# A change to a kernel

A Trainium2 kernel in raw Bass. Each change is traced through the code before it is run; then its result is given, and at the end why.

## The reference

~~~python
import numpy as np
import jax
import jax.numpy as jnp
def _softmax(x, axis=-1):
    return jax.nn.softmax(x, axis=axis)
def _gelu(x):
    return jax.nn.gelu(x, approximate=True)
def _silu(x):
    return jax.nn.silu(x)
def _sigmoid(x):
    return jax.nn.sigmoid(x)
def _layernorm(x, axis=-1, eps=1e-05):
    m = jnp.mean(x, axis=axis, keepdims=True)
    v = jnp.var(x, axis=axis, keepdims=True)
    return (x - m) / jnp.sqrt(v + eps)
def _scatter_add(tgt, idx, src, axis=0):
    return tgt.at[idx].add(src)
def _segment_sum(src, seg, n):
    return jax.ops.segment_sum(src, seg, n)
kernel_name = 'mk_adj_resnorm_d1_adj_r2_8ff179'
def setup_inputs(seed: int=0):
    np.random.seed(seed)
    _w = jnp.asarray
    def _rec_inputs():
        import jax
        import jax.numpy as jnp
        _gk = jax.random.key(seed)
        x = -0.000929 + 1 * jax.random.normal(jax.random.fold_in(_gk, 1), (8, 2048, 64), jnp.float32)
        _w = (1.0 + jnp.arange(2048, dtype=jnp.float32)) ** (-0.5)
        _w = _w / _w.mean()
        _pij = jnp.clip(0.00390625 * _w[:, None] * _w[None, :], 0.0, 1.0)
        _a = jax.random.uniform(jax.random.fold_in(_gk, 2), (8, 2048, 2048)) < _pij
        _a = jnp.logical_or(_a, jnp.eye(2048, dtype=bool))
        _af = _a.astype(jnp.float32)
        _af = _af * jax.random.uniform(jax.random.fold_in(_gk, 3), (8, 2048, 2048), jnp.float32, 0.05, 1)
        adj = _af
        return (x, adj)
    x, adj = _rec_inputs()
    def _L0_gnn_setup():
        import jax, jax.numpy as jnp
        import numpy as np
        B, N, C, R = (4, 2048, 64, 16)
        EPS = 1e-12
        key = jax.random.key(seed)
        k_x, k_w, k_u = jax.random.split(key, 3)
        x = jax.random.normal(k_x, (B, N, C), dtype=jnp.float32)
        W = jax.random.uniform(k_w, (B, N, N), dtype=jnp.float32)
        U = 0.01 * jax.random.normal(k_u, (N, R), dtype=jnp.float32)
        w_scale = jnp.asarray(1.0, dtype=jnp.float32)
        return {'x': x, 'W': W, 'U': U, 'w_scale': w_scale}
    _L0_gnn_all = _L0_gnn_setup()
    _L0_gnn_in = {k: v for k, v in _L0_gnn_all.items() if k in ('U', 'w_scale')}
    del _L0_gnn_all
    return {'x': x, 'adj': adj, 'L0_gnn_U': _L0_gnn_in['U'], 'L0_gnn_w_scale': _L0_gnn_in['w_scale']}
def reference(x, adj, L0_gnn_U, L0_gnn_w_scale):
    import jax
    import jax.numpy as jnp
    def _L0_gnn_ref(x, W, U, w_scale):
        import jax, jax.numpy as jnp
        import numpy as np
        B, N, C, R = (4, 2048, 64, 16)
        EPS = 1e-12
        Ws = 0.5 * (W + jnp.swapaxes(W, -1, -2))
        A = jax.nn.sigmoid(U @ U.T)
        K = Ws * A[None, :, :]
        deg = jnp.maximum(K.sum(axis=-1), EPS)
        d = jax.lax.rsqrt(deg)
        K = K * d[:, :, None] * d[:, None, :]
        return w_scale * jnp.einsum('bnm,bmc->bnc', K, x)
    x = _layernorm(x + _L0_gnn_ref(x, adj, L0_gnn_U, L0_gnn_w_scale), axis=-1)
    return x
_drawn_inputs = setup_inputs
def setup_inputs(seed=0):
    import zlib
    import numpy as np
    out = dict(_drawn_inputs(seed))
    spreads = {}
    factors = {'L0_gnn_U': 64.0}
    for name, (base, spread) in spreads.items():
        noise = np.random.default_rng([zlib.crc32(name.encode()), seed]).standard_normal(out[name].shape)
        drawn = base * np.exp(spread * noise) if base else spread * noise
        out[name] = jnp.asarray(drawn.astype(out[name].dtype))
    for name, factor in factors.items():
        out[name] = (out[name] * factor).astype(out[name].dtype)
    return out
~~~

## The kernel

This version passes the check below.

~~~python
from contextlib import ExitStack
import numpy as np
import concourse.bass as bass
from concourse import mybir
ALU = mybir.AluOpType
ACT = mybir.ActivationFunctionType
F32 = mybir.dt.float32
F32R = mybir.dt.float32r
AX_X = mybir.AxisListType.X
P = 128
G = 4
UW = G * P
DEG_EPS = 1e-12
LN_EPS = 1e-5
STEPS = [(1, 0), (1, 1), (0, 0), (2, 0), (3, 1), (3, 0), (2, 1), (3, 2), (2, 2), (3, 3)]
HALF0_STEP = 6
LOADS = [u for i, j in STEPS for u in (((i, j), (j, i)) if i != j else ((i, j),))]
PAIRS = [((1, 0), (0, 1)), ((0, 0), (1, 1)), ((0, 2), (0, 3)), ((1, 2), (1, 3)),
         ((2, 0), (3, 1)), ((3, 0), (2, 1)), ((3, 2), (2, 3)), ((2, 2), (3, 3))]
PAIR_OF = {u: q for q, pair in enumerate(PAIRS) for u in pair}
def lower_width(step, r):
    i, j = STEPS[step]
    return UW if i != j else P * (r + 1)
def upper_rows(step):
    return G if STEPS[step][0] != STEPS[step][1] else G - 1
LOWER = [(s, r) for s in range(len(STEPS)) for r in range(G)]
UPPER = [(s, r) for s in range(len(STEPS)) for r in range(upper_rows(s))]
NL, NU, NQ = len(LOWER), len(UPPER), len(PAIRS)
UPPERS_TO = [sum(upper_rows(t) for t in range(s + 1)) for s in range(len(STEPS))]
A_AT = [sum(lower_width(*g) for g in LOWER[:n]) for n in range(NL + 1)]
CARRIED = range(4, NQ)
CARRIED_PARTS = [4, 4, 3, 3, 2]
OWN_PARTS = {8: 4, 9: 4, 10: 8}
YT_STEP = 5
Y_COPY_STEP = 4
def kernel_body(nc, x, adj, u, w_scale, out):
    B, N, C = x.shape
    R = u.shape[1]
    NC = N // P
    NU_SIDE = N // UW
    assert N == NU_SIDE * UW and 2 * C == P and 4 * R <= P and NU_SIDE == 4
    with ExitStack() as ctx:
        def sb(name, shape, dt=F32, scope=ctx):
            return scope.enter_context(nc.sbuf_tensor(name, shape, dt))
        def sem(name):
            return ctx.enter_context(nc.semaphore(name))
        with ExitStack() as early:
            ut_a = sb("ut_a", [P, N], F32R, early)
            ut_b = sb("ut_b", [P, N], F32R, early)
            stack_a = sb("stack_a", [P, NC, P], F32, early)
            stack_b = sb("stack_b", [P, NC, P], F32, early)
        place = [(2, 2), (3, 3), (3, 2), (2, 3)]
        place += [n for n in LOADS if n not in place]
        K = {n: sb(f"k_{n[0]}{n[1]}", [P, G, UW]) for n in place}
        A = sb("gate", [P, A_AT[NL]])
        xt = sb("xt", [P, NC, C])
        z = sb("z", [P, NC, C])
        h = sb("h", [P, NC, C])
        y_sb = sb("y_sb", [P, 2, UW])
        ident = sb("ident", [P, P])
        deg_parts = sb("deg_parts", [P, NC, 5])
        deg = sb("deg", [P, NC])
        d = sb("d", [P, NC])
        f = sb("f", [P, NC])
        minus_half = sb("minus_half", [P, NC])
        mean = sb("mean", [P, NC])
        var = sb("var", [P, NC])
        rstd = sb("rstd", [P, NC])
        ws = sb("ws", [P, 1])
        u_sb = h[:, :, :].rearrange("p n c -> p (n c)")[:, 0:NC * R].rearrange("p (n r) -> p n r", n=NC)
        tw = ctx.enter_context(nc.psum_tensor("tw", [P, 2, UW], F32))
        kt = ctx.enter_context(nc.psum_tensor("kt", [P, 2, UW], F32))
        yp = ctx.enter_context(nc.psum_tensor("yp", [P, 2, UW], F32))
        yt = ctx.enter_context(nc.psum_tensor("yt", [P, 2, UW], F32))
        loaded = {n: sem(f"loaded_{n[0]}{n[1]}") for n in LOADS}
        u_loaded, ws_loaded, x_loaded, out_stored = sem("u_loaded"), sem("ws_loaded"), sem("x_loaded"), sem("out_stored")
        const_ready, ident_ready = sem("const_ready"), sem("ident_ready")
        high_ready, stack_ready = sem("high_ready"), sem("stack_ready")
        ut_done, ut_copied = sem("ut_done"), sem("ut_copied")
        uu_done, gate_ready = sem("uu_done"), sem("gate_ready")
        tw_done, sum_done, lower_done = sem("tw_done"), sem("sum_done"), sem("lower_done")
        kt_done, upper_done = sem("kt_done"), sem("upper_done")
        deg_summed, deg_ready, d_ready, z_ready = sem("deg_summed"), sem("deg_ready"), sem("d_ready"), sem("z_ready")
        prod_done, y_copied, yt_done = sem("prod_done"), sem("y_copied"), sem("yt_done")
        f_ready, y_scaled, h_ready = sem("f_ready"), sem("y_scaled"), sem("h_ready")
        h_summed, mean_ready, centered, squared = sem("h_summed"), sem("mean_ready"), sem("centered"), sem("squared")
        sq_summed, var_ready, rstd_ready, normed = sem("sq_summed"), sem("var_ready"), sem("rstd_ready"), sem("normed")
        first_unit = {m: min(q for q, pair in enumerate(PAIRS) for n in pair if n[1] == m) for m in range(NU_SIDE)}
        last_unit = {m: max(q for q, pair in enumerate(PAIRS) for n in pair if n[1] == m) for m in range(NU_SIDE)}
        def rows_of(t, b):
            return t[b, :, :].rearrange("(n p) c -> p n c", p=P)
        def per_row(v, n0, n1):
            return v[:, n0:n1].unsqueeze(2).broadcast_to([P, n1 - n0, C])
        block = ctx.enter_context(nc.Block())
        @block.sync
        def _(sp):
            def load_unit(b, n):
                i, j = n
                src = adj[b, i * UW:(i + 1) * UW, j * UW:(j + 1) * UW].rearrange("(g p) m -> p g m", p=P)
                sp.dma_start(K[n][:, :, :], src).then_inc(loaded[n], 16)
            sp.dma_start(u_sb, u.rearrange("(n p) r -> p n r", p=P)).then_inc(u_loaded, 16)
            for n in LOADS:
                if n in ((3, 2), (2, 3)):
                    sp.wait_ge(ut_done, 8)
                if n in ((2, 2), (3, 3)):
                    sp.wait_ge(uu_done, NL)
                load_unit(0, n)
            with sp.Fori(1, B) as b:
                passed = -1
                for n in LOADS:
                    if PAIR_OF[n] > passed:
                        passed = PAIR_OF[n]
                        sp.wait_ge(prod_done, b * NQ + (passed + 1 - NQ))
                    load_unit(b, n)
                sp.wait_ge(normed, b)
                sp.dma_start(rows_of(out, b - 1), h[:, :, :]).then_inc(out_stored, 16)
            sp.wait_ge(normed, B)
            sp.dma_start(rows_of(out, B - 1), h[:, :, :]).then_inc(out_stored, 16)
            sp.wait_ge(out_stored, 16 * B)
        @block.gpsimd
        def _(pool):
            nc.gpsimd.memset(ident[:, :], 0.0).then_inc(const_ready, 1)
            pool.wait_ge(const_ready, 1)
            nc.gpsimd.affine_select(out=ident[:, :], in_=ident[:, :], compare_op=ALU.not_equal, fill=1.0,
                                    base=0, pattern=[[-1, P]], channel_multiplier=1).then_inc(ident_ready, 1)
            nc.gpsimd.memset(minus_half[:, :], -0.5).then_inc(const_ready, 1)
            pool.wait_ge(const_ready, 2)
            def norm(b):
                pool.wait_ge(y_scaled, 2 * b + 2)
                nc.gpsimd.tensor_tensor(h[:, :, :], h[:, :, :], xt[:, :, :], ALU.add).then_inc(h_ready, 1)
                pool.wait_ge(mean_ready, b + 1)
                nc.gpsimd.tensor_tensor(h[:, :, :], h[:, :, :], per_row(mean, 0, NC),
                                        ALU.add).then_inc(centered, 1)
                pool.wait_ge(var_ready, b + 1)
                nc.gpsimd.tensor_tensor(rstd[:, :], var[:, :], minus_half[:, :], ALU.pow).then_inc(rstd_ready, 1)
                pool.wait_ge(rstd_ready, b + 1)
                nc.gpsimd.tensor_tensor(h[:, :, :], h[:, :, :], per_row(rstd, 0, NC),
                                        ALU.mult).then_inc(normed, 1)
            def degrees(b, half):
                pool.wait_ge(deg_ready, 2 * b + half + 1)
                s = slice(8 * half, 8 * half + 8)
                nc.gpsimd.tensor_tensor(d[:, s], deg[:, s], minus_half[:, s], ALU.pow).then_inc(d_ready, 1)
            degrees(0, 0)
            degrees(0, 1)
            with pool.Fori(1, B) as b:
                norm(b - 1)
                degrees(b, 0)
                degrees(b, 1)
            norm(B - 1)
        @block.tensor
        def _(pe):
            def transpose_adjacency(b, s, r, first):
                i, j = STEPS[s]
                g = s * G + r
                if r == 0:
                    pe.wait_ge(loaded[(j, i)], b * 16 + 16)
                if not (first and g < 2):
                    pe.wait_ge(sum_done, b * NL + (g - 1))
                for c in range(lower_width(s, r) // P):
                    t = pe.transpose(tw[:, g % 2, c * P:(c + 1) * P], K[(j, i)][:, c, r * P:(r + 1) * P],
                                     ident[:, :])
                t.then_inc(tw_done, 1)
            def transpose_rows(b, s, r, first):
                i, j = STEPS[s]
                g = UPPER.index((s, r))
                if r == 0:
                    pe.wait_ge(lower_done, b * NL + G * (s + 1))
                if not (first and g < 2):
                    pe.wait_ge(upper_done, b * NU + (g - 1))
                chunks = range(G) if i != j else range(r + 1, G)
                for k, c in enumerate(chunks):
                    t = pe.transpose(kt[:, g % 2, k * P:(k + 1) * P], K[(i, j)][:, c, r * P:(r + 1) * P],
                                     ident[:, :])
                t.then_inc(kt_done, 1)
            def product(b, q, c, first=False):
                if c == 0:
                    half = max(n[0] for n in PAIRS[q]) // 2
                    if q in (0, 4):
                        pe.wait_ge(z_ready, 2 * b + half + 1)
                    if q == 0 and not first:
                        pe.wait_ge(y_copied, 2 * b)
                for n, m in PAIRS[q]:
                    at = (m % 2) * C
                    t = pe.matmul(yp[at:at + C, m // 2, :], z[:, n * G + c, :], K[(n, m)][:, c, :],
                                  start=(q == first_unit[m] and c == 0), stop=(q == last_unit[m] and c == G - 1))
                if c == G - 1:
                    t.then_inc(prod_done, 1)
            def transpose_y(b, first):
                for k in range(2):
                    pe.wait_ge(y_copied, 2 * b + (k + 1))
                    if k == 0 and not first:
                        pe.wait_ge(y_scaled, 2 * b)
                    for c in range(G):
                        t = pe.transpose(yt[:, k, c * P:(c + 1) * P], y_sb[:, k, c * P:(c + 1) * P], ident[:, :])
                    t.then_inc(yt_done, 1)
            def outer_product(g):
                s, r = LOWER[g]
                i, j = STEPS[s]
                if g >= 2:
                    pe.wait_ge(gate_ready, g - 1)
                w = lower_width(s, r)
                pe.matmul(yt[:, g % 2, 0:w], ut_a[:, (i * G + r) * P:(i * G + r + 1) * P],
                          ut_b[:, j * UW:j * UW + w], start=True, stop=True).then_inc(uu_done, 1)
            def steps(b, first):
                carried = [(q, c) for q in CARRIED for c in range(G)]
                own = [(q, c) for q in range(NQ) if q not in CARRIED for c in range(G)]
                for s in range(len(STEPS) + 1):
                    parts = []
                    if s < len(CARRIED_PARTS) and not first:
                        parts = [(b - 1, *p) for p in carried[:CARRIED_PARTS[s]]]
                        carried = carried[CARRIED_PARTS[s]:]
                    elif s in OWN_PARTS:
                        parts = [(b, *p) for p in own[:OWN_PARTS[s]]]
                        own = own[OWN_PARTS[s]:]
                    if first and s < 8:
                        for g in range(5 * s, 5 * s + 5):
                            outer_product(g)
                    if s == YT_STEP and not first:
                        transpose_y(b - 1, False)
                    ups = upper_rows(s - 1) if s else 0
                    for r in range(G + 1):
                        if r < G and s < len(STEPS):
                            transpose_adjacency(b, s, r, first)
                        for part in parts[r * len(parts) // G:(r + 1) * len(parts) // G]:
                            product(*part, first=first)
                        if s and 1 <= r <= ups:
                            transpose_rows(b, s - 1, r - 1, first)
            pe.wait_ge(ident_ready, 1)
            for k, (src, dst) in enumerate([(stack_a, yp), (stack_a, yt), (stack_b, tw), (stack_b, kt)]):
                if k % 2 == 0:
                    pe.wait_ge(stack_ready, k // 2 + 1)
                for n in range(8):
                    t = pe.transpose(dst[:, n // G, (n % G) * P:(n % G + 1) * P], src[:, 8 * (k % 2) + n, :],
                                     ident[:, :])
                    if n % G == G - 1:
                        t.then_inc(ut_done, 1)
            pe.wait_ge(ut_copied, 8)
            steps(0, True)
            with pe.Fori(1, B) as b:
                steps(b, False)
            for q in CARRIED:
                for c in range(G):
                    product(B - 1, q, c)
            transpose_y(B - 1, False)
        @block.scalar
        def _(act):
            def gate_row(g):
                w = lower_width(*LOWER[g])
                act.wait_ge(uu_done, g + 1)
                nc.scalar.activation(A[:, A_AT[g]:A_AT[g] + w], yt[:, g % 2, 0:w],
                                     ACT.Sigmoid).then_inc(gate_ready, 1)
            def upper_row(b, s, r):
                i, j = STEPS[s]
                g = UPPER.index((s, r))
                c0, part = (0, i) if i != j else (P * (r + 1), 4)
                n = j * G + r
                act.wait_ge(kt_done, b * NU + (g + 1))
                nc.scalar.activation(K[(j, i)][:, r, c0:UW], kt[:, g % 2, 0:UW - c0], ACT.Copy,
                                     accum_out=deg_parts[:, n, part:part + 1]).then_inc(upper_done, 1)
            def copy_y(b):
                act.wait_ge(prod_done, b * NQ + NQ)
                for k in range(2):
                    nc.scalar.activation(y_sb[:, k, :], yp[:, k, :], ACT.Copy).then_inc(y_copied, 1)
            def square(b):
                act.wait_ge(centered, b + 1)
                nc.scalar.activation(y_sb[:, :, :].rearrange("p k w -> p (k w)"),
                                     h[:, :, :].rearrange("p n c -> p (n c)"), ACT.Square).then_inc(squared, 1)
            def load_x(b):
                act.dma_start(xt[:, :, :], rows_of(x, b)).then_inc(x_loaded, 16)
            def steps(b, first):
                for s in range(len(STEPS) + 1):
                    if first and s < 8:
                        for g in range(5 * s, 5 * s + 5):
                            gate_row(g)
                    for r in range(upper_rows(s - 1) if s else 0):
                        upper_row(b, s - 1, r)
                    if first:
                        continue
                    if s == Y_COPY_STEP:
                        act.wait_ge(sq_summed, b - 1) if False else None
                        copy_y(b - 1)
                    if s == 6:
                        act.wait_ge(h_ready, b)
                        load_x(b)
                    if s == 7:
                        square(b - 1)
            act.dma_start(ws[:, :], w_scale.partition_broadcast(P)).then_inc(ws_loaded, 16)
            load_x(0)
            act.wait_ge(ut_done, 8)
            for k in range(4):
                src = (tw, kt)[k // 2]
                nc.scalar.activation(ut_b[:, k * UW:(k + 1) * UW], src[:, k % 2, :], ACT.Copy).then_inc(ut_copied, 1)
            steps(0, True)
            with act.Fori(1, B) as b:
                steps(b, False)
            copy_y(B - 1)
            square(B - 1)
        @block.vector
        def _(dve):
            def add_row(b, g):
                s, r = LOWER[g]
                w = lower_width(s, r)
                row = K[STEPS[s]][:, r, 0:w]
                if r == 0:
                    dve.wait_ge(loaded[STEPS[s]], b * 16 + 16)
                dve.wait_ge(tw_done, b * NL + (g + 1))
                nc.vector.tensor_tensor(row, tw[:, g % 2, 0:w], row, ALU.add).then_inc(sum_done, 1)
            def gate_product(b, g, first):
                s, r = LOWER[g]
                i, j = STEPS[s]
                w = lower_width(s, r)
                row = K[(i, j)][:, r, 0:w]
                if first:
                    dve.wait_ge(gate_ready, g + 1)
                dve.wait_ge(sum_done, b * NL + (g + 1))
                nc.vector.tensor_tensor_reduce(row, row, A[:, A_AT[g]:A_AT[g] + w], 1.0, 0.0, ALU.mult, ALU.add,
                                               deg_parts[:, i * G + r, j:j + 1]).then_inc(lower_done, 1)
            def make_z(b, half, first):
                n0, n1 = 8 * half, 8 * half + 8
                top = len(STEPS) - 1 if half else HALF0_STEP
                dve.wait_ge(lower_done, b * NL + G * (top + 1))
                dve.wait_ge(upper_done, b * NU + UPPERS_TO[top])
                nc.vector.tensor_reduce(deg[:, n0:n1], deg_parts[:, n0:n1, :], AX_X, ALU.add).then_inc(deg_summed, 1)
                dve.wait_ge(deg_summed, 2 * b + (half + 1))
                nc.vector.tensor_scalar(deg[:, n0:n1], deg[:, n0:n1], 0.5, DEG_EPS, ALU.mult,
                                        ALU.max).then_inc(deg_ready, 1)
                dve.wait_ge(d_ready, 2 * b + (half + 1))
                dve.wait_ge(x_loaded, b * 16 + 16)
                if not first:
                    dve.wait_ge(prod_done, b * NQ)
                nc.vector.tensor_tensor(z[:, n0:n1, :], xt[:, n0:n1, :], per_row(d, n0, n1),
                                        ALU.mult).then_inc(z_ready, 1)
            def scale_y(b, first):
                nc.vector.tensor_scalar(f[:, :], d[:, :], ws[:, 0:1], 0.5, ALU.mult, ALU.mult).then_inc(f_ready, 1)
                dve.wait_ge(f_ready, b + 1)
                if not first:
                    dve.wait_ge(out_stored, b * 16)
                for k in range(2):
                    dve.wait_ge(yt_done, 2 * b + (k + 1))
                    src = yt[:, k, :].rearrange("p (c half e) -> p half c e", c=G, half=2)
                    fk = f[:, 8 * k:8 * k + 8].rearrange("p (half c) -> p half c", half=2).unsqueeze(3)
                    dst = h[:, 8 * k:8 * k + 8, :].rearrange("p (half c) e -> p half c e", half=2)
                    nc.vector.tensor_tensor(dst, src, fk.broadcast_to([P, 2, G, C]),
                                            ALU.mult).then_inc(y_scaled, 1)
            def row_mean(b):
                dve.wait_ge(h_ready, b + 1)
                nc.vector.tensor_reduce(mean[:, :], h[:, :, :], AX_X, ALU.add).then_inc(h_summed, 1)
                dve.wait_ge(h_summed, b + 1)
                nc.vector.tensor_scalar(mean[:, :], mean[:, :], -1.0 / C, None, ALU.mult).then_inc(mean_ready, 1)
            def row_var(b):
                dve.wait_ge(squared, b + 1)
                nc.vector.tensor_reduce(var[:, :], y_sb[:, :, :].rearrange("p k (n c) -> p (k n) c", c=C), AX_X,
                                        ALU.add).then_inc(sq_summed, 1)
                dve.wait_ge(sq_summed, b + 1)
                nc.vector.tensor_scalar(var[:, :], var[:, :], 1.0 / C, LN_EPS, ALU.mult,
                                        ALU.add).then_inc(var_ready, 1)
            def steps(b, first):
                for g in range(NL + 1):
                    if g < NL:
                        add_row(b, g)
                    if g:
                        gate_product(b, g - 1, first)
                    if g == G * 6 and not first:
                        scale_y(b - 1, False)
                    if g == G * 7 and not first:
                        row_mean(b - 1)
                    if g == G * 8 - 2 and not first:
                        row_var(b - 1)
                    if g == G * 8:
                        make_z(b, 0, first)
                make_z(b, 1, first)
            nc.vector.memset(deg_parts[:, :, :], 0.0)
            nc.vector.memset(stack_a[:, :, 4 * R:P], 0.0)
            nc.vector.memset(stack_b[:, :, 4 * R:P], 0.0)
            dve.wait_ge(u_loaded, 16)
            for part, t in ((0, stack_a), (2, stack_a), (0, stack_b), (1, stack_b)):
                last = nc.vector.tensor_copy(t[:, :, part * R:(part + 1) * R].bitcast(F32R), u_sb)
            last.then_inc(high_ready, 1)
            dve.wait_ge(high_ready, 1)
            high = stack_a[:, :, 0:R]
            for t, parts in ((stack_a, (1, 3)), (stack_b, (2, 3))):
                for part in parts:
                    last = nc.vector.tensor_tensor(t[:, :, part * R:(part + 1) * R], u_sb, high, ALU.subtract)
                last.then_inc(stack_ready, 1)
            for k in range(4):
                dve.wait_ge(ut_done, k + 1)
                nc.vector.tensor_copy(ut_a[:, k * UW:(k + 1) * UW], (yp, yt)[k // 2][:, k % 2, :]).then_inc(ut_copied, 1)
            dve.wait_ge(ws_loaded, 16)
            steps(0, True)
            with dve.Fori(1, B) as b:
                steps(b, False)
            scale_y(B - 1, False)
            row_mean(B - 1)
            row_var(B - 1)
_INS = ["x", "adj", "L0_gnn_U", "L0_gnn_w_scale"]
def kernel(**inputs):
    import concourse.bacc as bacc
    from concourse.bass_utils import run_bass_kernel_spmd
    nc = bacc.Bacc("TRN2", target_bir_lowering=False, num_devices=1, dynamic_dma_scratch_size=4096)
    arrays, args = {}, []
    for name in _INS:
        a = np.ascontiguousarray(inputs[name])
        if a.ndim == 0:
            a = a.reshape(1)
        arrays[f"in_{name}_dram"] = a
        args.append(nc.dram_tensor(f"in_{name}_dram", a.shape, mybir.dt.from_np(a.dtype), kind="ExternalInput").ap())
    shape = inputs["x"].shape
    args.append(nc.dram_tensor("out_dram", shape, mybir.dt.from_np(np.dtype("float32")), kind="ExternalOutput").ap())
    kernel_body(nc, *args)
    result = run_bass_kernel_spmd(nc, [arrays], core_ids=[0])
    return result.results[0]["out_dram"]
~~~

## The check

Each version is built for the chip and then run in the instruction-level simulator with its race detector on. The run must end, and the outputs must be finite and agree with the reference within bounds. A version can fail by a data race, a semaphore race, a deadlock, NaN or inf, wrong values, a read of memory that it has not written, or a refusal by the build. The simulator fills memory that was never written with NaN and refuses most reads of bytes that still belong to an earlier tile.

## Change 1, to the kernel above

~~~diff
--- before.py
+++ after.py
@@ -28,11 +28,11 @@
 NL, NU, NQ = len(LOWER), len(UPPER), len(PAIRS)
 UPPERS_TO = [sum(upper_rows(t) for t in range(s + 1)) for s in range(len(STEPS))]
 A_AT = [sum(lower_width(*g) for g in LOWER[:n]) for n in range(NL + 1)]
-CARRIED = range(4, NQ)
-CARRIED_PARTS = [4, 4, 3, 3, 2]
-OWN_PARTS = {8: 4, 9: 4, 10: 8}
-YT_STEP = 5
-Y_COPY_STEP = 4
+OWN = 2
+CARRIED_PARTS = [6, 2, 3, 4, 3, 3, 3]
+OWN_PARTS = [0] * 9 + [4, 4]
+LAST_CARRIED_STEP = len(CARRIED_PARTS) - 1
+SCALE_Y_AT, MEAN_AT, VAR_AT, DEG0_AT, Z0_AT = 30, 34, 38, 32, 35
 def kernel_body(nc, x, adj, u, w_scale, out):
     B, N, C = x.shape
     R = u.shape[1]
@@ -54,6 +54,7 @@
         K = {n: sb(f"k_{n[0]}{n[1]}", [P, G, UW]) for n in place}
         A = sb("gate", [P, A_AT[NL]])
         xt = sb("xt", [P, NC, C])
+        x_keep = sb("x_keep", [P, NC, C])
         z = sb("z", [P, NC, C])
         h = sb("h", [P, NC, C])
         y_sb = sb("y_sb", [P, 2, UW])
@@ -74,6 +75,7 @@
         yt = ctx.enter_context(nc.psum_tensor("yt", [P, 2, UW], F32))
         loaded = {n: sem(f"loaded_{n[0]}{n[1]}") for n in LOADS}
         u_loaded, ws_loaded, x_loaded, out_stored = sem("u_loaded"), sem("ws_loaded"), sem("x_loaded"), sem("out_stored")
+        x_kept = sem("x_kept")
         const_ready, ident_ready = sem("const_ready"), sem("ident_ready")
         high_ready, stack_ready = sem("high_ready"), sem("stack_ready")
         ut_done, ut_copied = sem("ut_done"), sem("ut_copied")
@@ -125,12 +127,15 @@
                                     base=0, pattern=[[-1, P]], channel_multiplier=1).then_inc(ident_ready, 1)
             nc.gpsimd.memset(minus_half[:, :], -0.5).then_inc(const_ready, 1)
             pool.wait_ge(const_ready, 2)
-            def norm(b):
+            def add_x(b):
                 pool.wait_ge(y_scaled, 2 * b + 2)
-                nc.gpsimd.tensor_tensor(h[:, :, :], h[:, :, :], xt[:, :, :], ALU.add).then_inc(h_ready, 1)
+                pool.wait_ge(x_kept, b + 1)
+                nc.gpsimd.tensor_tensor(h[:, :, :], h[:, :, :], x_keep[:, :, :], ALU.add).then_inc(h_ready, 1)
+            def center(b):
                 pool.wait_ge(mean_ready, b + 1)
                 nc.gpsimd.tensor_tensor(h[:, :, :], h[:, :, :], per_row(mean, 0, NC),
                                         ALU.add).then_inc(centered, 1)
+            def divide(b):
                 pool.wait_ge(var_ready, b + 1)
                 nc.gpsimd.tensor_tensor(rstd[:, :], var[:, :], minus_half[:, :], ALU.pow).then_inc(rstd_ready, 1)
                 pool.wait_ge(rstd_ready, b + 1)
@@ -143,10 +148,14 @@
             degrees(0, 0)
             degrees(0, 1)
             with pool.Fori(1, B) as b:
-                norm(b - 1)
+                add_x(b - 1)
                 degrees(b, 0)
+                center(b - 1)
+                divide(b - 1)
                 degrees(b, 1)
-            norm(B - 1)
+            add_x(B - 1)
+            center(B - 1)
+            divide(B - 1)
         @block.tensor
         def _(pe):
             def transpose_adjacency(b, s, r, first):
@@ -174,9 +183,8 @@
                 t.then_inc(kt_done, 1)
             def product(b, q, c, first=False):
                 if c == 0:
-                    half = max(n[0] for n in PAIRS[q]) // 2
                     if q in (0, 4):
-                        pe.wait_ge(z_ready, 2 * b + half + 1)
+                        pe.wait_ge(z_ready, 2 * b + q // 4 + 1)
                     if q == 0 and not first:
                         pe.wait_ge(y_copied, 2 * b)
                 for n, m in PAIRS[q]:
@@ -202,21 +210,18 @@
                 pe.matmul(yt[:, g % 2, 0:w], ut_a[:, (i * G + r) * P:(i * G + r + 1) * P],
                           ut_b[:, j * UW:j * UW + w], start=True, stop=True).then_inc(uu_done, 1)
             def steps(b, first):
-                carried = [(q, c) for q in CARRIED for c in range(G)]
-                own = [(q, c) for q in range(NQ) if q not in CARRIED for c in range(G)]
+                carried = [(b - 1, q, c) for q in range(OWN, NQ) for c in range(G)]
+                own = [(b, q, c) for q in range(OWN) for c in range(G)]
                 for s in range(len(STEPS) + 1):
                     parts = []
-                    if s < len(CARRIED_PARTS) and not first:
-                        parts = [(b - 1, *p) for p in carried[:CARRIED_PARTS[s]]]
-                        carried = carried[CARRIED_PARTS[s]:]
-                    elif s in OWN_PARTS:
-                        parts = [(b, *p) for p in own[:OWN_PARTS[s]]]
-                        own = own[OWN_PARTS[s]:]
+                    if s <= LAST_CARRIED_STEP and not first:
+                        at = sum(CARRIED_PARTS[:s])
+                        parts += carried[at:at + CARRIED_PARTS[s]]
+                    at = sum(OWN_PARTS[:s])
+                    parts += own[at:at + OWN_PARTS[s]]
                     if first and s < 8:
                         for g in range(5 * s, 5 * s + 5):
                             outer_product(g)
-                    if s == YT_STEP and not first:
-                        transpose_y(b - 1, False)
                     ups = upper_rows(s - 1) if s else 0
                     for r in range(G + 1):
                         if r < G and s < len(STEPS):
@@ -225,6 +230,8 @@
                             product(*part, first=first)
                         if s and 1 <= r <= ups:
                             transpose_rows(b, s - 1, r - 1, first)
+                        if s == LAST_CARRIED_STEP + 1 and r == 1 and not first:
+                            transpose_y(b - 1, False)
             pe.wait_ge(ident_ready, 1)
             for k, (src, dst) in enumerate([(stack_a, yp), (stack_a, yt), (stack_b, tw), (stack_b, kt)]):
                 if k % 2 == 0:
@@ -238,7 +245,7 @@
             steps(0, True)
             with pe.Fori(1, B) as b:
                 steps(b, False)
-            for q in CARRIED:
+            for q in range(OWN, NQ):
                 for c in range(G):
                     product(B - 1, q, c)
             transpose_y(B - 1, False)
@@ -265,6 +272,12 @@
                 act.wait_ge(centered, b + 1)
                 nc.scalar.activation(y_sb[:, :, :].rearrange("p k w -> p (k w)"),
                                      h[:, :, :].rearrange("p n c -> p (n c)"), ACT.Square).then_inc(squared, 1)
+            def keep_x(b, first):
+                act.wait_ge(x_loaded, b * 16 + 16)
+                if not first:
+                    act.wait_ge(h_ready, b)
+                nc.scalar.activation(x_keep[:, :, :].rearrange("p n c -> p (n c)"),
+                                     xt[:, :, :].rearrange("p n c -> p (n c)"), ACT.Copy).then_inc(x_kept, 1)
             def load_x(b):
                 act.dma_start(xt[:, :, :], rows_of(x, b)).then_inc(x_loaded, 16)
             def steps(b, first):
@@ -276,13 +289,15 @@
                         upper_row(b, s - 1, r)
                     if first:
                         continue
-                    if s == Y_COPY_STEP:
-                        act.wait_ge(sq_summed, b - 1) if False else None
+                    if s == 2:
+                        act.wait_ge(z_ready, 2 * b)
+                        act.wait_ge(x_kept, b)
+                        load_x(b)
+                    if s == LAST_CARRIED_STEP:
                         copy_y(b - 1)
-                    if s == 6:
-                        act.wait_ge(h_ready, b)
-                        load_x(b)
-                    if s == 7:
+                    if s == SCALE_Y_AT // G + 1:
+                        keep_x(b, False)
+                    if s == MEAN_AT // G + 1:
                         square(b - 1)
             act.dma_start(ws[:, :], w_scale.partition_broadcast(P)).then_inc(ws_loaded, 16)
             load_x(0)
@@ -290,6 +305,7 @@
             for k in range(4):
                 src = (tw, kt)[k // 2]
                 nc.scalar.activation(ut_b[:, k * UW:(k + 1) * UW], src[:, k % 2, :], ACT.Copy).then_inc(ut_copied, 1)
+            keep_x(0, True)
             steps(0, True)
             with act.Fori(1, B) as b:
                 steps(b, False)
@@ -315,7 +331,7 @@
                 dve.wait_ge(sum_done, b * NL + (g + 1))
                 nc.vector.tensor_tensor_reduce(row, row, A[:, A_AT[g]:A_AT[g] + w], 1.0, 0.0, ALU.mult, ALU.add,
                                                deg_parts[:, i * G + r, j:j + 1]).then_inc(lower_done, 1)
-            def make_z(b, half, first):
+            def sum_degrees(b, half):
                 n0, n1 = 8 * half, 8 * half + 8
                 top = len(STEPS) - 1 if half else HALF0_STEP
                 dve.wait_ge(lower_done, b * NL + G * (top + 1))
@@ -324,6 +340,8 @@
                 dve.wait_ge(deg_summed, 2 * b + (half + 1))
                 nc.vector.tensor_scalar(deg[:, n0:n1], deg[:, n0:n1], 0.5, DEG_EPS, ALU.mult,
                                         ALU.max).then_inc(deg_ready, 1)
+            def make_z(b, half, first):
+                n0, n1 = 8 * half, 8 * half + 8
                 dve.wait_ge(d_ready, 2 * b + (half + 1))
                 dve.wait_ge(x_loaded, b * 16 + 16)
                 if not first:
@@ -360,14 +378,17 @@
                         add_row(b, g)
                     if g:
                         gate_product(b, g - 1, first)
-                    if g == G * 6 and not first:
+                    if g == SCALE_Y_AT and not first:
                         scale_y(b - 1, False)
-                    if g == G * 7 and not first:
+                    if g == DEG0_AT:
+                        sum_degrees(b, 0)
+                    if g == MEAN_AT and not first:
                         row_mean(b - 1)
-                    if g == G * 8 - 2 and not first:
+                    if g == Z0_AT:
+                        make_z(b, 0, first)
+                    if g == VAR_AT and not first:
                         row_var(b - 1)
-                    if g == G * 8:
-                        make_z(b, 0, first)
+                sum_degrees(b, 1)
                 make_z(b, 1, first)
             nc.vector.memset(deg_parts[:, :, :], 0.0)
             nc.vector.memset(stack_a[:, :, 4 * R:P], 0.0)
~~~

### Trace

1. Hunks in order.
 - Constants: `CARRIED` becomes `OWN = 2`; `CARRIED_PARTS = [6, 2, 3, 4, 3, 3, 3]`; `OWN_PARTS` puts 4 at steps 9 and 10; DVE places 30, 34, 38, 32, 35.
 - New SBUF `x_keep` [P,16,64]; new semaphore `x_kept`.
 - GpSimd: `norm` is split into `add_x`, `center`, `divide`, with `degrees(b, 0)` between; `add_x` reads `x_keep`.
 - PE: the `z_ready` wait uses `q // 4`; carried parts are q 2..7 and own parts q 0..1; `transpose_y` moves to step 7, r 1; the tail runs q 2..7.
 - ACT: `keep_x` is added, `load_x` moves to s 2, `copy_y` to s 6, `keep_x` to s 8, `square` to s 9.
 - DVE: `make_z` is split into `sum_degrees` and `make_z`, at new places.
 - The `PAIRS`, `STEPS`, `LOADS` and `load_unit` lines are untouched.

2. Counts of parts. Carried: 6 pairs of 4 chunks = 24, and 6+2+3+4+3+3+3 = 24. Own: 2 pairs of 4 = 8, and 4+4 = 8. `own[at:at + OWN_PARTS[s]]` at s = 10 reads `OWN_PARTS[10]`; the list has 9+2 = 11 entries. No part is lost or doubled, and `prod_done` rises by 8 per batch.

3. Space. K is 16 x 8192 = 131072. `gate` is (6 x 2048 + 4 x 1280) x 4 = 69632. `xt`, `x_keep`, `z`, `h` are 4 x 4096 = 16384. `y_sb` is 4096, `ident` 512, `deg_parts` 320, seven [P,16] tensors 448, `ws` 4. The sum is 222468 bytes. The early tensors (4 x 8192 = 32768) are overlaid by the first four K units, 32768. The Trainium skill gives 224 KiB active = 229376 less the DMA scratch; with `dynamic_dma_scratch_size=4096` that leaves about 225,100. The margin is about 2,600 bytes, enough for padding of small tensors. It fits if the scratch argument is counted per partition.

4. Batch 0. Can the first pass complete? The PE reaches product q 0 at s = 9, r = 0, after transpose g = 36, which waits `sum_done` 35. DVE reaches `sum_degrees(0, 0)` at g = 32. It needs `lower_done` 28 and `upper_done` for steps up to 6, whose transposes the PE issues in s = 7; those need adjacency transposes up to g = 31 and `sum_done` 30, already given. `make_z(0, 0)` at g = 35 needs `d_ready` 1 from `degrees(0, 0)` and `x_loaded` 16. Products then find `z_ready` 1. For half 1, `sum_degrees(0, 1)` waits `upper_done` of step 9, issued in s = 10 beside q 1, which needs only half 0. Batch 0 ends with `prod_done` = 2, since only q 0 and q 1 belong to it.

5. `x_keep` in batch 0: `keep_x(0, True)` waits `x_loaded` 16 and writes it; `add_x(0)` waits `x_kept` 1 before its read. In batch 1, `load_x(1)` waits `z_ready` 2 and `x_kept` 1, so both readers of `xt` have finished. These close. The operands are SBUF for GpSimd and ACT, which is legal.

6. z for the carried pairs. q 2 and q 3 use rows 0 and 1, half 0 of z, covered by the wait at q 0. q 4 waits `z_ready` 2*b+2, which covers rows 2 and 3. The `q // 4` rewrite gives the same numbers as before.

7. Reloads in batch 1 against carried products. The sync queue does, per unit, `if PAIR_OF[n] > passed: ... sp.wait_ge(prod_done, b * NQ + (passed + 1 - NQ))`. For b = 1:
 - (1,0), (0,1): pair 0, wait 1. Met by batch 0.
 - (1,1), (0,0): pair 1, wait 2. Met by batch 0.
 - (2,0): pair 4, so `passed` jumps from 1 to 4 and the wait is 8 + 5 - 8 = 5.
 - (0,2): pair 2, no wait of its own, but it is issued after (2,0)'s wait on the same sequencer.
 So unit (0,2) of batch 1 arrives only after q 4 of batch 0 is complete: `prod_done` 5.

8. When does the PE complete q 4 of batch 0? The carried index is (q-2)*4+c, so q 4 holds indices 8..11. Step 0 takes 0..5, step 1 takes 6..7, step 2 takes 8..10. Index 11, (q 4, c 3), falls into step 3, which takes 11..14. Only c == G-1 increments `prod_done`, so at the end of step 2 it stands at 4 (q 0, q 1, q 2, q 3).

9. Inside step 3, does the product come before the wait? The order for r = 0 is `transpose_adjacency(b, s, r, first)` and then `for part in parts[r * len(parts) // G:...]`. With 4 parts, r = 0 issues parts[0:1], index 11, after the transpose. `transpose_adjacency(1, 3, 0)` has (i, j) = (2, 0) and runs `pe.wait_ge(loaded[(j, i)], b * 16 + 16)`, that is `loaded_02` >= 32. It stands at 16 from batch 0.

10. Closing the cycle. The PE waits for `loaded_02` = 32. The DMA that gives it sits behind the sync wait `prod_done` >= 5. That increment is attached to the matmul of (4, 3), behind the waiting transpose in PE order. Does PE reordering help? The Trainium skill (TensorE page) says only LDWEIGHTS is pulled ahead while MATMULs stay in program order, and a transpose is a matmul; nothing releases the product early. No other instruction increments `prod_done` or `loaded_02`.

11. Contrast with the old split as a check of the arithmetic. Old carried pairs began at q 4, and step 0 took 4 parts, so q 4 finished in step 0 and `prod_done` was 5 well before step 3. The new split brings 11 of the needed 12 parts before step 3.

12. Could a race stop the run earlier? In batch 1, steps 0 to 2, the sync queue's loads overwrite only (1,0), (0,1), (1,1), (0,0), whose products q 0 and q 1 are counted. The carried products read other K units and an unchanged z. yp is not read by ACT until `copy_y` at s = 6, which waits `prod_done` 8. `yt` was last read by the gate rows, and PE does not write it until s = 7. `deg_parts` columns are rewritten by DVE after its own half-1 sum, and by ACT only after batch-1 `lower_done`. Nothing unordered is met before the stall.

13. The later places (`keep_x` waiting `h_ready`, `square`, `center` after `degrees(b, 0)`) lie past step 3 of batch 1 and are never reached.

14. Weighing. The circular wait in step 9 and step 10 holds on every schedule at the first trip of the loop, b = 1. The narrow space margin is the only competing way to fail, and the sum fits. The forecast is a deadlock between PE, the sync queue and the load of unit (0,2).

Verdict before the run: it deadlocks (chance of passing: 2 in 100).

### Result

The version deadlocked.

~~~text
DeadlockException: Deadlock detected!
simulate(): machine quiescent with 7 timeline(s) still parked — deadlock:
  Core 0: SP waits for PE, PE waits for SP.
  The program has branches, so an instruction said to be still to come may never run.
  Core 0: SP is stuck at I-2344 (FusedRegOps, just before kernel.py:102): prod_done (Sem138) is 4 and must be >= 5. PE I-762 (Matmult, kernel.py:192) adds 1 on each pass of its loop, and PE is stuck in that loop at I-884; 13 more instructions would add to it.
  Core 0: PE is stuck at I-884 (RegisterAlu, just before kernel.py:169): loaded_02 (Sem105) is 16 and must be >= 32. SP I-118 (DMACopy, kernel.py:102) would add 16, but comes 3 instructions after I-2344, where SP is stuck.
  Core 0: DVE is stuck at I-2075 (RegisterAlu, just before kernel.py:323): loaded_20 (Sem104) is 16 and must be >= 32. SP I-113 (DMACopy, kernel.py:102) would add 16, but comes 1 instruction after I-2344, where SP is stuck.
  Core 0: ACT is stuck at I-1601 (Activation, kernel.py:265): kt_done (Sem132) is 43 and must be >= 44. PE I-795 (Matmult, kernel.py:181) adds 1 on each pass of its loop, and PE is stuck in that loop at I-884; 35 more instructions would add to it.
  Core 0: PL is stuck at I-214 (EventSemaphore, just before kernel.py:133): y_scaled (Sem142) is 0 and must be >= 2. DVE I-2204 (TensorTensor, kernel.py:361) would add 1, but comes 79 instructions after I-2075, where DVE is stuck; 3 more instructions would add to it.
~~~

## Trying a fix

Steps 7 to 10 of the trace already found this fault: `prod_done` is 4 where SP needs 5, and `loaded_02` is 16 where PE needs 32. `CARRIED_PARTS` sets it off. A repair must finish all 12 parts through pair 4 before step 3; moving one part from step 3 to step 2 does so.

~~~diff
--- before.py
+++ after.py
@@ -30,5 +30,5 @@
 A_AT = [sum(lower_width(*g) for g in LOWER[:n]) for n in range(NL + 1)]
 OWN = 2
-CARRIED_PARTS = [6, 2, 3, 4, 3, 3, 3]
+CARRIED_PARTS = [6, 2, 4, 3, 3, 3, 3]
 OWN_PARTS = [0] * 9 + [4, 4]
 LAST_CARRIED_STEP = len(CARRIED_PARTS) - 1
~~~

The running totals become 6, 8, 12, 15, 18, 21, 24. Pair 4 ends in step 2, pair 5 in step 4, pair 6 in step 5 and pair 7 in step 6, each before its reloaded units are needed. The total and SBUF use are unchanged. The remaining risk is the moved `keep_x`, `square` and degree waits, never reached before; their waits appear acyclic and their buffers ordered. Chance of passing: 90 in 100.

The patched version passed the check.

The pass confirms that the new split ends the cycle; it was not run on a chip. The patch cures the fault and gives up only one part's place in step 3. "A repair must finish all 12 parts" is false: `LOADS` with `(0, 2)` ahead of `(2, 0)` would also break the cycle. "never reached before" is false of the degree waits: `sum_degrees(0, 0)` and `make_z(0, 0)` ran in batch 0.

## Why change 1 failed

The code decides this case: on an in-order queue, a product whose count releases a reload has to come before any wait on that reload or on a load queued behind it. `LOADS`, `PAIR_OF`, `OWN` and `CARRIED_PARTS` fix that order together. Before the change, pair 4 was the first carried pair and ended in step 0.

A chip would hang too (not run): the Trainium skill's TensorE page keeps MATMULs in program order, and its hang guide names unsatisfiable semaphore waits as a cause.

The trace in hindsight. The forecast was right, and steps 7 to 10 decided it. One sentence is false as written: step 10's "No other instruction increments `prod_done` or `loaded_02`". The last matmul of every product adds to `prod_done`, and `loaded_02` has its batch 0 load as well. Step 10's conclusion stands, because every increment still to come lies behind the stalled PE or the stalled sync queue. Step 3's total of 222468 bytes recounts; its proviso, "if the scratch argument is counted per partition", was an assumption. The runs settle that the build accepts the space, but not how the scratch is counted. Step 12's view that nothing unordered comes before the stall agrees with both results. The later places in step 13 were not reached by the failing run; the patched version goes through them and passes.

To carry over. When products are moved between steps of an in-order queue, sum the chunks issued before each wait for a reloaded unit, and check that the last chunk behind the reload's `prod_done` threshold comes ahead of that wait. Count waits of units loaded earlier on the same queue as well.
